# A change to a kernel

A Trainium2 kernel in Tile for eight cores. Each change is traced through the code before it is run; then its result is given, and at the end why.

## The inputs

From the reference program:

~~~python
kernel_name = 'mk_adj_resnorm_d2_adj_256_227f5c'
def setup_float32(seed: int = 0):
    np.random.seed(seed)
    _w = jnp.asarray
    def _rec_inputs():
        import jax
        import jax.numpy as jnp
        _gk = jax.random.key(0)
        x = -0.0003929 + 0.9999 * jax.random.normal(jax.random.fold_in(_gk, 1), (8, 2048, 256), jnp.float32)
        _w = (1.0 + jnp.arange(2048, dtype=jnp.float32)) ** -0.5
        _w = _w / _w.mean()
        _pij = jnp.clip(0.00195312 * _w[:, None] * _w[None, :], 0.0, 1.0)
        _a = jax.random.uniform(jax.random.fold_in(_gk, 2), (2048, 2048)) < _pij
        _a = jnp.logical_or(_a, jnp.swapaxes(_a, -1, -2))
        _a = jnp.logical_or(_a, jnp.eye(2048, dtype=bool))
        _af = _a.astype(jnp.float32)
        _af = _af * jax.random.uniform(jax.random.fold_in(_gk, 3), (2048, 2048), jnp.float32, 0.05, 1)
        adj = _af
        return x, adj
    x, adj = _rec_inputs()
    def _L0_gnn_setup():
        import jax, jax.numpy as jnp
        import numpy as np
        EPS = 1e-05
        def _batchnorm(x, gamma, beta):
            mu = jnp.mean(x, axis=0)
            var = jnp.var(x, axis=0)
            return (x - mu) * jax.lax.rsqrt(var + EPS) * gamma + beta
        key = jax.random.key(0)
        ks = jax.random.split(key, 4)
        b, n, d, h, o = (32, 2048, 256, 512, 256)
        features = jax.random.normal(ks[0], (b, n, d), dtype=jnp.float32)
        A = jax.random.uniform(ks[1], (n, n), dtype=jnp.float32)
        lim1 = float(np.sqrt(6.0 / (d + h)))
        W1 = jax.random.uniform(ks[2], (h, d), minval=-lim1, maxval=lim1, dtype=jnp.float32)
        b1 = jnp.zeros((h,), jnp.float32)
        lim2 = float(np.sqrt(6.0 / (h + o)))
        W2 = jax.random.uniform(ks[3], (o, h), minval=-lim2, maxval=lim2, dtype=jnp.float32)
        b2 = jnp.zeros((o,), jnp.float32)
        g1 = jnp.ones((h,), jnp.float32)
        be1 = jnp.zeros((h,), jnp.float32)
        g2 = jnp.ones((o,), jnp.float32)
        be2 = jnp.zeros((o,), jnp.float32)
        return {'features': features, 'A': A, 'W1': W1, 'b1': b1, 'g1': g1, 'be1': be1, 'W2': W2, 'b2': b2, 'g2': g2, 'be2': be2}
    _L0_gnn_all = _L0_gnn_setup()
    _L0_gnn_in = {k: v for k, v in _L0_gnn_all.items() if k in ('W1', 'b1', 'g1', 'be1', 'W2', 'b2', 'g2', 'be2', )}
    del _L0_gnn_all
    def _L1_gnn_setup():
        import jax, jax.numpy as jnp
        import numpy as np
        B, N, IN_DIM, OUT_DIM, H = (2, 4096, 256, 256, 4)
        HEAD_DIM = OUT_DIM // H
        EDGE_P = 0.01
        key = jax.random.key(0)
        k1, k2, k3 = jax.random.split(key, 3)
        h = jax.random.normal(k1, (B, N, IN_DIM), dtype=jnp.float32)
        W = jax.random.normal(k2, (IN_DIM, 3 * OUT_DIM), dtype=jnp.float32) / np.sqrt(IN_DIM)
        adj = (jax.random.uniform(k3, (N, N)) < EDGE_P).astype(jnp.float32)
        adj = jnp.maximum(adj, jnp.eye(N, dtype=jnp.float32))
        return {'h': h, 'W': W, 'adj': adj}
    _L1_gnn_all = _L1_gnn_setup()
    _L1_gnn_in = {k: v for k, v in _L1_gnn_all.items() if k in ('W', )}
    del _L1_gnn_all
    return {
        "x": x,
        "adj": adj,
        "L0_gnn_W1": _L0_gnn_in["W1"],
        "L0_gnn_b1": _L0_gnn_in["b1"],
        "L0_gnn_g1": _L0_gnn_in["g1"],
        "L0_gnn_be1": _L0_gnn_in["be1"],
        "L0_gnn_W2": _L0_gnn_in["W2"],
        "L0_gnn_b2": _L0_gnn_in["b2"],
        "L0_gnn_g2": _L0_gnn_in["g2"],
        "L0_gnn_be2": _L0_gnn_in["be2"],
        "L1_gnn_W": _L1_gnn_in["W"],
    }
def setup_inputs():
    return {k: jnp.asarray(v).astype(jnp.bfloat16) for k, v in setup_float32(0).items()}
~~~

## The kernel

This version passes the check below.

~~~python
import concourse.bass as bass
from concourse import mybir
FP = mybir.dt.float32
BF = mybir.dt.bfloat16
AF = mybir.ActivationFunctionType
ALU = mybir.AluOpType
AX = mybir.AxisListType
GROUPS = [list(range(8))]
EPS = 1e-5
N = 2048
D = 256
NT = 16
def input_shard_spec():
    return {}
def bc(ap, axis, shape):
    return ap.unsqueeze(axis).to_broadcast(shape)
def after(tc, inst, other, why):
    tc.add_manual_dep(inst.ins, other.ins.name,
                      mybir.DependencyInfo(mybir.DependencyClass.Sync, mybir.DependencyReason.DATA), reason=why)
def kernel(tc, ins, outs):
    nc = tc.nc
    V, S, G, T, SY = nc.vector, nc.scalar, nc.gpsimd, nc.tensor, nc.sync
    x, adj, out = ins["x"], ins["adj"], outs[0]
    W1, W2, W = ins["L0_gnn_W1"], ins["L0_gnn_W2"], ins["L1_gnn_W"]
    cpool = tc.alloc_tile_pool(name="const", bufs=1)
    early = tc.alloc_tile_pool(name="early", bufs=1)
    S.preload_act_table_set("natural_log_exp_and_others")
    pid = SY.partition_id()
    vpid = V.partition_id()
    sh = [early.tile([128, N], BF, name=f"sh{s}") for s in range(2)]
    adjv = adj.rearrange("(p r s) m -> p r s m", r=8, s=2)
    for s in range(2):
        SY.dma_start(out=sh[s][:], in_=adjv[:, bass.ds(pid, 1), s, :].rearrange("p r m -> p (r m)"))
    xb, xlds = [], []
    w1n = early.tile([128, 4, D], BF, name="w1n")
    w2n = early.tile([128, 2, 512], BF, name="w2n")
    wq = cpool.tile([128, 2, 768], BF, name="wq")
    gb1 = cpool.tile([128, 2, 4], BF, name="gb1")
    gb2 = cpool.tile([128, 2, 2], BF, name="gb2")
    for b in range(8):
        t = early.tile([128, NT, D], BF, name=f"x{b}")
        xlds.append(SY.dma_start(out=t[:], in_=x[b].rearrange("(p t) d -> p t d", t=NT)))
        xb.append(t)
        if b == 0:
            xlds.append(SY.dma_start(out=w1n[:], in_=W1.rearrange("(b p) d -> p b d", p=128)))
        if b == 1:
            xown = cpool.tile([128, 8, 2, D], BF, name="xown")
            xv = x.rearrange("b (p r s) d -> p b r (s d)", r=8, s=2)
            xlds.append(SY.dma_start(out=xown[:].rearrange("p b s d -> p b (s d)"),
                                     in_=xv[:, :, bass.ds(pid, 1), :].rearrange("p b r f -> p b (r f)")))
            xlds.append(SY.dma_start(out=w2n[:], in_=W2.rearrange("(b p) h -> p b h", p=128)))
        if b == 3:
            xlds.append(SY.dma_start(out=wq[:], in_=W.rearrange("(k p) c -> p k c", p=128)))
            for gb, nm in ((gb1, "1"), (gb2, "2")):
                for i, v in enumerate(("g", "be")):
                    xlds.append(SY.dma_start(out=gb[:, i, :], in_=ins[f"L0_gnn_{v}{nm}"].rearrange("(b p) -> p b", p=128)))
    for i in range(3, len(xlds)):
        after(tc, xlds[i], xlds[i - 2], "few loads in flight")
    idf = cpool.tile([128, 128], FP, name="idf")
    G.memset(idf[:], 1.0)
    G.affine_select(out=idf[:], in_=idf[:], compare_op=ALU.is_equal, fill=0.0, base=0,
                    pattern=[[-1, 128]], channel_multiplier=1)
    ones = cpool.tile([128, 128], BF, name="ones")
    epsc = cpool.tile([128, 1], FP, name="epsc")
    onec = cpool.tile([128, 1], FP, name="onec")
    idb = cpool.tile([128, 128], BF, name="idb")
    sel = {k: cpool.tile([8 * k, k], FP, name=f"sel{k}") for k in (16, 8, 4)}
    def select(k):
        V.tensor_reduce(out=sel[k][:], in_=idf[0:8 * k, 0:8 * k].rearrange("p (r k) -> p k r", k=k), axis=AX.X, op=ALU.add)
    mask = cpool.tile([128, NT, 256], BF, name="mask")
    ATs = early.tile([128, NT, 256], BF, name="ATs")
    w1t = early.tile([128, 2, 512], BF, name="w1t")
    w2t = early.tile([128, 4, D], BF, name="w2t")
    st1 = cpool.tile([128, 4, 4, 6], FP, name="st1")
    st2 = cpool.tile([128, 2, 4, 6], FP, name="st2")
    ps1 = tc.alloc_tile_pool(name="ps1", bufs=1, space=bass.MemoryType.PSUM)
    def warm(n):
        p = ps1.tile([128, 512], FP, name="warm", tag="w", bufs=3)
        for _ in range(n):
            T.matmul(p[:], lhsT=idb[:], rhs=sh[0][:, 0:512], start=True, stop=True)
    def gather_sum(pl, k, name, meanwhile=None):
        pt = ps1.tile([k, 128], FP, name=f"{name}_pt", tag="misc", bufs=2)
        T.transpose(pt[:], pl, idf[:])
        mine = cpool.tile([k, 128], FP, name=f"{name}_mine")
        V.tensor_copy(out=mine[:], in_=pt[:])
        every = cpool.tile([8 * k, 128], FP, name=f"{name}_every")
        with tc.collective(replica_groups=GROUPS, shared_outs=[every[:]], sems=1) as cc:
            (recv,) = cc.sems
            inc = cc.remote_dma_broadcast_einops(every[:], mine[:], remote_sem=recv, repeat="R p f -> S (R p) f")
            trig = cc.last_trigger
            cc.wait_inc(recv, inc, acquire=[every[:]])
        if meanwhile:
            meanwhile()
        tot = ps1.tile([128, k], FP, name=f"{name}_tot", tag="misc", bufs=2)
        T.matmul(tot[:], lhsT=every[:], rhs=sel[k][:], start=True, stop=True)
        return tot, trig
    shv = [sh[s][:].rearrange("q (p t) -> q t p", t=NT) for s in range(2)]
    rr = cpool.tile([128, 2, 3], FP, name="rr")
    dg = cpool.tile([128, 2, 128], FP, name="dg")
    rs = cpool.tile([128, 2], FP, name="rs")
    pl0 = cpool.tile([128, 16], FP, name="pl0")
    cs = ps1.tile([128, 2, 16], FP, name="cs", tag="misc", bufs=2)
    flips = {}
    def flip(q, s):
        if s == 0:
            flips[q] = ps1.tile([128, 4, 256], BF, name="trp", tag="w", bufs=3)
        for i in range(4):
            T.transpose(flips[q][:, i, s * 128:(s + 1) * 128], shv[s][:, 4 * q + i, :], idb[:])
        if s == 1:
            (S.copy if q == 1 else V.tensor_copy)(out=mask[:, 4 * q:4 * q + 4, :], in_=flips.pop(q)[:])
    def diag(s):
        V.scalar_tensor_tensor(
            out=dg[:, s, :],
            in0=sh[s][:].rearrange("q (p r u) -> q u r p", r=8, u=2)[:, s, bass.ds(vpid, 1), :].rearrange("q r p -> q (r p)"),
            scalar=-1.0, in1=idf[:], op0=ALU.mult, op1=ALU.mult)
        V.tensor_reduce(out=rr[:, s, 2:3], in_=dg[:, s, :], axis=AX.X, op=ALU.add)
    def flip_rest():
        for q in range(3):
            flip(q, 1)
        for x_ in range(2):
            flip(3, x_)
    with tc.manual_schedule(engines={mybir.EngineType.DVE, mybir.EngineType.PE, mybir.EngineType.Activation}):
        V.memset(ones[:], 1.0)
        V.memset(epsc[:], EPS)
        V.memset(onec[:], 1.0)
        V.memset(rr[:], 0.0)
        for s in range(2):
            for t in range(NT):
                T.matmul(cs[:, s, t:t + 1], lhsT=shv[s][:, t, :], rhs=ones[:, 0:1], start=True, stop=True)
            if s == 0:
                V.tensor_copy(out=idb[:], in_=idf[:])
                for q in range(3):
                    flip(q, 0)
        for s, cut in ((0, 1024), (1, 768)):
            n = (N - cut) // 256
            S.activation(ATs[:, 0:n, :].rearrange("p a b -> p (a b)"), sh[s][:, cut:], AF.Copy, accum_out=rr[:, s, 0:1])
            diag(s)
            V.tensor_reduce(out=rr[:, s, 1:2], in_=sh[s][:, 0:cut], axis=AX.X, op=ALU.add)
            if s == 0:
                select(16)
        V.tensor_reduce(out=pl0[:], in_=cs[:].rearrange("p s t -> p t s"), axis=AX.X, op=ALU.add)
        V.tensor_reduce(out=rs[:], in_=rr[:], axis=AX.X, op=ALU.add)
        V.tensor_tensor(out=pl0[:, bass.ds(vpid * 2, 2)], in0=pl0[:, bass.ds(vpid * 2, 2)], in1=rs[:], op=ALU.add)
        deg, trig = gather_sum(pl0[:], 16, "deg", flip_rest)
        warm(4)
        dinv = cpool.tile([128, 16], FP, name="dinv")
        S.activation(dinv[:], deg[:], AF.Ln, bias=onec[:])
        S.activation(dinv[:], dinv[:], AF.Exp, scale=-0.5)
        for t in range(NT):
            V.tensor_scalar(out=ATs[:, t, :], in0=mask[:, t, :], scalar1=dinv[:, t:t + 1], scalar2=None, op0=ALU.mult)
        down = cpool.tile([128, 2], FP, name="down")
        V.tensor_copy(out=down[:], in_=dinv[:, bass.ds(vpid * 2, 2)])
        dgi = cpool.tile([128, 2, 128], BF, name="dgi")
        for s in range(2):
            V.tensor_scalar(out=dgi[:, s, :], in0=idb[:], scalar1=down[:, s:s + 1], scalar2=None, op0=ALU.mult)
        dbp = ps1.tile([128, 256], FP, name="dbp", tag="misc", bufs=2)
        T.matmul(dbp[:], lhsT=ones[:], rhs=dgi[:].rearrange("p a b -> p (a b)"), start=True, stop=True)
        dbc = cpool.tile([128, 256], FP, name="dbc")
        V.tensor_copy(out=dbc[:], in_=dbp[:])
    for k in (8, 4):
        select(k)
        V.tensor_scalar(out=sel[k][:], in0=sel[k][:], scalar1=0.125, scalar2=None, op0=ALU.mult)
    for ld in xlds[2:5]:
        after(tc, ld, trig, "the exchange goes ahead of the bulk loads")
    def turn_weights():
        for b in range(4):
            p = ps1.tile([128, 2, 128], BF, name="wtp", tag="w", bufs=3)
            for k in range(2):
                T.transpose(p[:, k, :], w1n[:, b, k * 128:(k + 1) * 128], idb[:])
            S.copy(out=w1t[:, :, b * 128:(b + 1) * 128], in_=p[:])
        for b in range(2):
            p = ps1.tile([128, 4, 128], BF, name="wtp2", tag="w", bufs=3)
            for k in range(4):
                T.transpose(p[:, k, :], w2n[:, b, k * 128:(k + 1) * 128], idb[:])
            S.copy(out=w2t[:, :, b * 128:(b + 1) * 128], in_=p[:])
    h, oT = [], []
    for c in range(4):
        if c == 0:
            deg_done = tc.manual_schedule(engines={mybir.EngineType.PE, mybir.EngineType.Activation})
            deg_done.__enter__()
        agg = early.tile([128, 2, 2, 256], BF, name="agg", tag="agg", bufs=2)
        for bb in range(2):
            b = 2 * c + bb
            p = ps1.tile([128, 2, 256], FP, name="aggp", tag="z", bufs=3)
            for d in range(2):
                for t in range(NT):
                    T.matmul(p[:, d, :], lhsT=xb[b][:, t, d * 128:(d + 1) * 128], rhs=ATs[:, t, :], start=(t == 0), stop=False)
                for s in range(2):
                    T.matmul(p[:, d, s * 128:(s + 1) * 128], lhsT=xown[:, b, s, d * 128:(d + 1) * 128], rhs=dgi[:, s, :],
                             start=False, stop=(s == 1))
            V.tensor_tensor(out=agg[:, :, bb, :], in0=p[:], in1=bc(dbc[:], 1, [128, 2, 256]), op=ALU.mult)
        if c == 0:
            turn_weights()
            deg_done.__exit__(None, None, None)
        h.append(early.tile([128, 4, 512], BF, name=f"h{c}"))
        for hb in range(4):
            p = ps1.tile([128, 512], FP, name="hp", tag="w", bufs=3)
            for k in range(2):
                T.matmul(p[:], lhsT=w1t[:, k, hb * 128:(hb + 1) * 128], rhs=agg[:, k, :, :].rearrange("p a b -> p (a b)"),
                         start=(k == 0), stop=(k == 1))
            bst = V.bn_stats(out=st1[:, hb, c, :], in_=p[:])
            S.copy(out=h[c][:, hb, :], in_=p[:])
        if c == 1:
            m01 = V.tensor_scalar(out=mask[:], in0=mask[:], scalar1=0.0, scalar2=None, op0=ALU.not_equal)
            after(tc, m01, bst, "not ahead of the scaling")
    def bn_coeffs(st, nb, gb, name, pre):
        mv = cpool.tile([128, nb, 2], FP, name=f"{name}_mv")
        for b in range(nb):
            V.bn_aggr(out=mv[:, b, :], in_=st[:, b, :, :])
        pl = cpool.tile([128, 2, nb], FP, name=f"{name}_pl")
        V.tensor_copy(out=pl[:, 0, :], in_=mv[:, :, 0])
        V.tensor_tensor(out=pl[:, 1, :], in0=mv[:, :, 0], in1=mv[:, :, 0], op=ALU.mult)
        V.tensor_tensor(out=pl[:, 1, :], in0=pl[:, 1, :], in1=mv[:, :, 1], op=ALU.add)
        warm(pre)
        tot, _ = gather_sum(pl[:].rearrange("p a b -> p (a b)"), 2 * nb, name, lambda: warm(4))
        warm(8)
        sq = cpool.tile([128, nb], FP, name=f"{name}_sq")
        S.activation(sq[:], tot[:, 0:nb], AF.Square)
        var = cpool.tile([128, nb], FP, name=f"{name}_var")
        V.tensor_tensor(out=var[:], in0=tot[:, nb:2 * nb], in1=sq[:], op=ALU.subtract)
        sc = cpool.tile([128, nb], FP, name=f"{name}_sc")
        S.activation(sc[:], var[:], AF.Ln, bias=epsc[:])
        S.activation(sc[:], sc[:], AF.Exp, scale=-0.5)
        V.tensor_tensor(out=sc[:], in0=sc[:], in1=gb[:, 0, :], op=ALU.mult)
        sf = cpool.tile([128, nb], FP, name=f"{name}_sf")
        V.tensor_tensor(out=sf[:], in0=tot[:, 0:nb], in1=sc[:], op=ALU.mult)
        V.tensor_tensor(out=sf[:], in0=gb[:, 1, :], in1=sf[:], op=ALU.subtract)
        return sc, sf
    with tc.manual_schedule(engines={mybir.EngineType.PE}):
        sc1, sf1 = bn_coeffs(st1, 4, gb1, "bn1", 4)
        for c in range(4):
            for b in range(4):
                if b % 2 == 0:
                    S.activation(h[c][:, b, :], h[c][:, b, :], AF.Relu, bias=sf1[:, b:b + 1], scale=sc1[:, b:b + 1])
                else:
                    V.tensor_scalar(out=h[c][:, b, :], in0=h[c][:, b, :], scalar1=sc1[:, b:b + 1], scalar2=sf1[:, b:b + 1],
                                    op0=ALU.mult, op1=ALU.add)
                    V.tensor_scalar(out=h[c][:, b, :], in0=h[c][:, b, :], scalar1=0.0, scalar2=None, op0=ALU.max)
            oT.append(cpool.tile([128, 2, 512], BF, name=f"oT{c}"))
            for o in range(2):
                p = ps1.tile([128, 512], FP, name="op", tag="w", bufs=3)
                for k in range(4):
                    T.matmul(p[:], lhsT=w2t[:, k, o * 128:(o + 1) * 128], rhs=h[c][:, k, :], start=(k == 0), stop=(k == 3))
                V.bn_stats(out=st2[:, o, c, :], in_=p[:])
                S.copy(out=oT[c][:, o, :], in_=p[:])
        FIRST, LEAD = 2, 3
        zs = {}
        def skip(g, pool, tag):
            zs[g] = pool.tile([128, 2, 256], FP, name="z", tag=tag, bufs=2 if tag == "p" else 3)
            T.matmul(zs[g][:], lhsT=idb[:], rhs=xown[:, g, :, :], start=True, stop=False)
        for g in range(LEAD):
            skip(g, ps1, "z")
        sc2, sf2 = bn_coeffs(st2, 2, gb2, "bn2", 1)
    ds = cpool.tile([128, 2, 128], BF, name="ds")
    dt_ = cpool.tile([128, 2, 128], BF, name="dt")
    for o in range(2):
        V.tensor_scalar(out=ds[:, o, :], in0=idb[:], scalar1=sc2[:, o:o + 1], scalar2=None, op0=ALU.mult)
        V.tensor_scalar(out=dt_[:, o, :], in0=idb[:], scalar1=sf2[:, o:o + 1], scalar2=None, op0=ALU.mult)
    qt, kvs = [], []
    for g in range(8):
        qt.append(cpool.tile([128, 2, 256], BF, name=f"q{g}"))
        kv = cpool.tile([128, 1032], BF, name=f"kvs{g}")
        G.memset(kv[:, 512:1032], 1.0)
        kvs.append(kv)
    early.release()
    x1 = xown
    late = tc.alloc_tile_pool(name="late", bufs=1, reuse_waits="tile")
    work = tc.alloc_tile_pool(name="work", bufs=2)
    def stats(z, n, nm):
        st = work.tile([128, n, 6], FP, name=f"{nm}st")
        mv = work.tile([128, n, 2], FP, name=f"{nm}mv")
        for i in range(n):
            V.bn_stats(out=st[:, i, :], in_=z[:, i, :])
            V.bn_aggr(out=mv[:, i, :], in_=st[:, i, :])
        return mv
    def rstd(mv, n, nm):
        r = work.tile([128, n], FP, name=f"{nm}r")
        S.activation(r[:], mv[:, :, 1], AF.Ln, bias=epsc[:])
        S.activation(r[:], r[:], AF.Exp, scale=-0.5)
        return r
    def normalise(E, z, mv, r, dst, n):
        for i in range(n):
            E.tensor_scalar(out=dst[:, i, :], in0=z[:, i, :], scalar1=mv[:, i, 0:1], scalar2=r[:, i:i + 1],
                            op0=ALU.subtract, op1=ALU.mult)
    KVR = 5
    def exchange(g, pieces):
        every = late.tile([128, 8, 1032], BF, name="kvr", tag="kvr", bufs=KVR)
        with tc.collective(replica_groups=GROUPS, shared_outs=[every[:]], sems=len(pieces)) as cc:
            incs = [cc.remote_dma_broadcast_einops(every[:, :, a:b], kvs[g][:, a:b], remote_sem=sem, repeat="R p f -> S p R f")
                    for sem, (a, b) in zip(cc.sems, pieces)]
            for sem, inc, (a, b) in zip(cc.sems, incs, pieces):
                cc.wait_inc(sem, inc, acquire=[every[:, :, a:b]])
        return every
    kvr = {}
    half = cpool.tile([128, 2], FP, name="half")
    V.memset(half[:], -0.5)
    def run(pieces):
        for _ in pieces:
            pass
    def rows(g):
        z = zs[g]
        T.matmul(z[:], lhsT=ones[:], rhs=bc(dt_[:].rearrange("p a b -> p (a b)"), 1, [128, 2, 256]), start=False, stop=False)
        yield
        for i in range(2):
            col = (g % 2) * 256 + i * 128
            for o in range(2):
                T.matmul(z[:, i, o * 128:(o + 1) * 128], lhsT=oT[g // 2][:, o, col:col + 128], rhs=ds[:, o, :],
                         start=False, stop=(i == 1 and o == 1))
        mv = stats(z, 2, "ln1")
        normalise(V, z, mv, rstd(mv, 2, "ln1"), x1[:, g, :, :], 2)
        yield
    xts = {}
    def turn(g, pool, tag):
        tp = pool.tile([128, 2, 256], BF, name="tp", tag=tag, bufs=2 if tag == "p" else 3)
        for i in range(2):
            for k in range(2):
                T.transpose(tp[:, k, i * 128:(i + 1) * 128], x1[:, g, i, k * 128:(k + 1) * 128], idb[:])
        xts[g] = work.tile([128, 2, 256], BF, name="xt")
        V.tensor_copy(out=xts[g][:], in_=tp[:])
        yield
    def keys(g, pool, tag):
        xt = xts[g]
        kk = pool.tile([128, 2, 256], FP, name="kk", tag=tag, bufs=2 if tag == "p" else 3)
        for a in range(2):
            for k in range(2):
                T.matmul(kk[:, a, :], lhsT=wq[:, k, 256 + a * 128:256 + (a + 1) * 128], rhs=xt[:, k, :],
                         start=(k == 0), stop=(k == 1))
            yield
        S.copy(out=kvs[g][:, 0:512], in_=kk[:].rearrange("p a n -> p (a n)"))
        vp = pool.tile([128, 2, 256], FP, name="vp", tag=tag, bufs=2 if tag == "p" else 3)
        for i in range(2):
            for k in range(2):
                T.matmul(vp[:, i, :], lhsT=xt[:, k, i * 128:(i + 1) * 128], rhs=wq[:, k, 512:768], start=(k == 0), stop=(k == 1))
            yield
        (V.tensor_copy if g % 2 == 0 or g >= FIRST else S.copy)(
            out=kvs[g][:, 512:1032].rearrange("p (i h d) -> p i h d", i=2, h=4)[:, :, :, 0:64],
            in_=vp[:].rearrange("p i (h d) -> p i h d", h=4))
        kvr[g] = exchange(g, [(0, 512), (512, 1032)] if g == 0 else [(0, 1032)])
    def queries(g, pool, tag):
        xt = xts.pop(g)
        qp = pool.tile([128, 2, 256], FP, name="qp", tag=tag, bufs=2 if tag == "p" else 3)
        for a in range(2):
            for k in range(2):
                T.matmul(qp[:, a, :], lhsT=wq[:, k, a * 128:(a + 1) * 128], rhs=xt[:, k, :], start=(k == 0), stop=(k == 1))
            yield
        S.copy(out=qt[g][:], in_=qp[:])
    with tc.manual_schedule(engines={mybir.EngineType.PE, mybir.EngineType.Pool}):
        for g in range(LEAD):
            run(rows(g))
        run(turn(0, ps1, "w"))
        run(keys(0, ps1, "w"))
        run(queries(0, ps1, "w"))
        run(turn(1, ps1, "w"))
        run(keys(1, ps1, "w"))
        run(queries(1, ps1, "w"))
    ps1.release()
    pss = tc.alloc_tile_pool(name="pss", bufs=2, space=bass.MemoryType.PSUM, reuse_waits="tile")
    psp = tc.alloc_tile_pool(name="psp", bufs=2, space=bass.MemoryType.PSUM, reuse_waits="tile")
    psa = tc.alloc_tile_pool(name="psa", bufs=1, space=bass.MemoryType.PSUM, reuse_waits="tile")
    accs, pms = {}, {}
    rc = cpool.tile([128, 8, 2, 4], FP, name="rc")
    WHOLE, HALVES = [0, 1], ([0], [1])
    HEADS = [(2 * b + a, a, slice(64 * b, 64 * b + 64)) for a in range(2) for b in range(2)]
    def scores(g, ii, n, shift=None):
        js, c0, w = ([n], 0, 256) if len(ii) == 2 else ([2 * n, 2 * n + 1], ii[0] * 128, 128)
        s = pss.tile([128, 4, len(js), w], FP, name="s", tag="s")
        for x_, j in enumerate(js):
            for sl, a, half_ in HEADS:
                k0 = a * 256 + (j % 2) * 128
                T.matmul(s[:, sl, x_, :], lhsT=kvr[g][half_, j // 2, k0:k0 + 128], rhs=qt[g][half_, a, c0:c0 + w],
                         start=True, stop=(shift is None))
                if shift is not None:
                    r0 = half_.start
                    T.matmul(s[:, sl, x_, :], lhsT=idb[r0:r0 + 4, r0 + sl:r0 + sl + 1].to_broadcast([4, 128]),
                             rhs=shift[r0:r0 + 4, c0:c0 + w], start=False, stop=True)
        e = work.tile([128, 4, len(js), w], BF, name="e", tag="e", bufs=3)
        S.activation(e[:], s[:], AF.Exp, scale=0.125)
        pm = work.tile([128, 4, len(js), w], BF, name="pm", tag="pm", bufs=6)
        V.tensor_tensor(out=pm[:], in0=e[:], in1=bc(mask[:, js[0]:js[-1] + 1, c0:c0 + w], 1, [128, 4, len(js), w]), op=ALU.mult)
        pms[g, ii[0], n] = js, pm
    def values(g, ii, n):
        js, pm = pms.pop((g, ii[0], n))
        if n == 0:
            accs[g, ii[0]] = [psa.tile([128, 4, 65], FP, name="acc", tag=f"acc{i}") for i in ii]
        for x_, j in enumerate(js):
            for i in ii:
                c0 = 0 if len(ii) == 1 else i * 128
                for hh in range(4):
                    v0 = 512 + (j % 2) * 260 + hh * 65
                    T.matmul(accs[g, ii[0]][i - ii[0]][:, hh, :], lhsT=pm[:, 2 * (hh % 2) + hh // 2, x_, c0:c0 + 128],
                             rhs=kvr[g][:, j // 2, v0:v0 + 65], start=(j == 0 and hh == 0), stop=(j == NT - 1),
                             skip_group_check=True)
    outv = out.rearrange("b (p r s) d -> b p r (s d)", r=8, s=2)
    def finish(g, ii, quick, flags):
        n, i0 = len(ii), ii[0]
        z = work.tile([128, n, 256], FP, name="z2", tag="z2", bufs=3)
        for i, a in enumerate(accs.pop((g, i0))):
            V.reciprocal(out=rc[:, g, i0 + i, :], in_=a[:, :, 64])
            V.tensor_tensor(out=z[:, i, :].rearrange("p (h d) -> p h d", h=4), in0=a[:, :, 0:64],
                            in1=bc(rc[:, g, i0 + i, :], 2, [128, 4, 64]), op=ALU.mult)
        V.tensor_tensor(out=z[:], in0=z[:], in1=x1[:, g, i0:i0 + n, :], op=ALU.add)
        w = n * 256 + 2 * flags
        y = work.tile([128, w], BF, name="y", tag="y")
        mv = stats(z, n, "ln2")
        yv = y[:, 0:n * 256].rearrange("p (s d) -> p s d", s=n)
        if quick == 1:
            r = rstd(mv, n, "ln2")
            if flags:
                safe(y[:, n * 256:w])
            normalise(V, z, mv, r, yv, n)
        else:
            r = work.tile([128, n], FP, name="ln2p")
            G.tensor_scalar(out=r[:], in0=mv[:, :, 1], scalar1=EPS, scalar2=None, op0=ALU.add)
            G.tensor_tensor(out=r[:], in0=r[:], in1=half[:, 0:n], op=ALU.pow)
            normalise(V if quick == 0 else G, z, mv, r, yv, n)
        every = late.tile([128, 8, w], BF, name="yr", tag="yr" if n == 2 else "yh", bufs=2)
        with tc.collective(replica_groups=GROUPS, shared_outs=[every[:]], sems=1) as cc:
            (recv,) = cc.sems
            inc = cc.remote_dma_broadcast_einops(every[:], y[:], remote_sem=recv, repeat="R p f -> S p R f")
            cc.wait_inc(recv, inc, acquire=[every[:]])
        SY.dma_start(out=outv[g][:, :, i0 * 256:(i0 + n) * 256], in_=every[:, :, 0:n * 256])
        return every
    def safe(dst):
        lo = work.tile([128, 64], FP, name="lo")
        flat = rc[:].rearrange("p g i h -> p (g i h)")
        V.tensor_scalar(out=lo[:], in0=flat, scalar1=1e-30, scalar2=None, op0=ALU.is_ge)
        hi = work.tile([128, 64], FP, name="hi")
        V.tensor_scalar(out=hi[:], in0=flat, scalar1=1e20, scalar2=None, op0=ALU.is_le)
        V.tensor_tensor(out=lo[:], in0=lo[:], in1=hi[:], op=ALU.mult)
        V.tensor_reduce(out=dst[:, 0:1], in_=lo[:], axis=AX.X, op=ALU.min)
        V.tensor_copy(out=dst[:, 1:2], in_=dst[:, 0:1])
    steps = [(g, WHOLE, n) for g in range(7) for n in range(NT)] + [(7, ii, n) for ii in HALVES for n in range(8)]
    waiting = []
    def drain(lag):
        last = None
        while len(waiting) > lag:
            g, ii, n = waiting.pop(0)
            values(g, ii, n)
            if n == (15 if len(ii) == 2 else 7):
                last = finish(g, ii, ii[0] if len(ii) == 1 else -1, ii == [1])
        return last
    def later(g):
        if g >= LEAD:
            skip(g, psp, "p")
            yield from rows(g)
            for _ in range(6):
                yield
        yield from turn(g, psp, "p")
        for _ in range(2):
            yield
        yield from keys(g, psp, "p")
        run(queries(g, psp, "p"))
        yield
    def lag(ii, n):
        if len(ii) == 1:
            return (3, 3, 3, 4, 5, 4, 3, 2)[n]
        return 3 if n < 3 or n > 11 else 4 if n == 3 or n > 8 else 5
    todo = (piece for g in range(FIRST, 8) for piece in later(g))
    with tc.manual_schedule(engines={mybir.EngineType.PE, mybir.EngineType.Pool}):
        for g, ii, n in steps:
            scores(g, ii, n)
            waiting.append((g, ii, n))
            next(todo, None)
            drain(lag(ii, n))
        last = drain(0)
    flag = work.tile([128, 1], BF, name="flag")
    V.tensor_reduce(out=flag[:], in_=last[:, :, 256], axis=AX.X, op=ALU.min)
    cnt = psa.tile([1, 1], FP, name="cnt", tag="acc0")
    T.matmul(cnt[:], lhsT=flag[:], rhs=ones[:, 0:1], start=True, stop=True)
    unsafe = work.tile([1, 1], mybir.dt.int32, name="unsafe")
    V.tensor_scalar(out=unsafe[:], in0=cnt[:], scalar1=127.5, scalar2=None, op0=ALU.is_lt)
    redo = nc.values_load(unsafe[0:1, 0:1], min_val=0, max_val=1)
    with tc.If(redo > 0):
        fb = tc.alloc_tile_pool(name="fb", bufs=1)
        for g in range(8):
            kvr[g] = exchange(g, [(0, 1032)])
            shift = fb.tile([68, 2, 128], BF, name="shift", tag="shift", bufs=1)
            for i in range(2):
                pen = late.tile([128, 8, 256], BF, name="pen", tag="yr", bufs=2)
                for j in range(NT):
                    p = pss.tile([128, 128], BF, name="pent", tag="s")
                    T.transpose(p[:], mask[:, j, i * 128:(i + 1) * 128], idb[:])
                    V.tensor_scalar(out=pen[:, j // 2, (j % 2) * 128:(j % 2) * 128 + 128], in0=p[:], scalar1=1.0, scalar2=3e38,
                                    op0=ALU.subtract, op1=ALU.mult)
                m = fb.tile([128, 4, 8], FP, name="m", tag="m", bufs=2)
                for r in range(8):
                    s = pss.tile([128, 4, 256], FP, name="sm", tag="s")
                    for sl, a, half_ in HEADS:
                        T.matmul(s[:, sl, :], lhsT=qt[g][half_, a, i * 128:(i + 1) * 128],
                                 rhs=kvr[g][half_, r, a * 256:a * 256 + 256], start=True, stop=True)
                    for a in range(2):
                        sm = fb.tile([128, 2, 256], FP, name="smm", tag="smm", bufs=1)
                        V.tensor_tensor(out=sm[:], in0=s[:, 2 * a:2 * a + 2, :], in1=bc(pen[:, r, :], 1, [128, 2, 256]), op=ALU.add)
                        V.tensor_reduce(out=m[:, 2 * a:2 * a + 2, r], in_=sm[:], axis=AX.X, op=ALU.max)
                mx = fb.tile([128, 4], FP, name="mx", tag="mx", bufs=2)
                V.tensor_reduce(out=mx[:], in_=m[:], axis=AX.X, op=ALU.max)
                p = pss.tile([4, 128], FP, name="mt", tag="s")
                T.transpose(p[:], mx[:], idf[:])
                for r0 in (0, 64):
                    V.tensor_scalar(out=shift[r0:r0 + 4, i, :], in0=p[:], scalar1=-1.0, scalar2=None, op0=ALU.mult)
            for j in range(NT):
                scores(g, WHOLE, j, shift[:].rearrange("h i n -> h (i n)"))
                values(g, WHOLE, j)
            finish(g, WHOLE, 1, False)
        fb.release()
    for p in (psa, psp, pss, work, late, cpool):
        p.release()
~~~

## The check

Each version is built for the chip and then run in the instruction-level simulator with its race detector on. The run must end, and the outputs must be finite and agree with the reference within bounds. A version can fail by a data race, a semaphore race, a deadlock, NaN or inf, wrong values, a read of memory that it has not written, or a refusal by the build. The simulator fills memory that was never written with NaN and refuses most reads of bytes that still belong to an earlier tile. Tile gives a tile its slot at its first write; tiles of one tag take their slots in the order in which the code first writes them, while other ready work may be reordered; a deadlock over slots is found when the kernel is built. The race detector takes semaphore waits and drains, with what follows from them, as order. Queue order serves between TensorE's matmuls and transposes, except in the row-tile case below; on another engine it does not order a compute instruction's write after an earlier compute instruction's read, whatever the distance. It also counts as data races, when nothing orders them, two engines on one PSUM bank and 32-partition quadrant, reads included; two matmuls from different row tiles of one tiling mode into one bank and quadrant; and two Pool instructions in which different Q7 cores both read or both write the same 16 partitions, the cores being counted from each operand's start partition. A wait on an engine's compute instruction covers its earlier compute instructions. Most reads of SBUF or PSUM bytes last written under another tensor's name are refused, padding included.

## Change 1, to the kernel above

~~~diff
--- before.py
+++ after.py
@@ -396,39 +396,44 @@
         z = work.tile([128, n, 256], FP, name="z2", tag="z2", bufs=3)
         for i, a in enumerate(accs.pop((g, i0))):
             V.reciprocal(out=rc[:, g, i0 + i, :], in_=a[:, :, 64])
-            V.tensor_tensor(out=z[:, i, :].rearrange("p (h d) -> p h d", h=4), in0=a[:, :, 0:64],
-                            in1=bc(rc[:, g, i0 + i, :], 2, [128, 4, 64]), op=ALU.mult)
-        V.tensor_tensor(out=z[:], in0=z[:], in1=x1[:, g, i0:i0 + n, :], op=ALU.add)
-        w = n * 256 + 2 * flags
-        y = work.tile([128, w], BF, name="y", tag="y")
+            for hh in range(4):
+                cols = slice(hh * 64, hh * 64 + 64)
+                V.scalar_tensor_tensor(out=z[:, i, cols], in0=a[:, hh, 0:64], scalar=rc[:, g, i0 + i, hh:hh + 1],
+                                       in1=x1[:, g, i0 + i, cols], op0=ALU.mult, op1=ALU.add)
+        w = n * 256 + 6 * flags
+        y = ylast if flags else work.tile([128, w], BF, name="y", tag="y")
         mv = stats(z, n, "ln2")
         yv = y[:, 0:n * 256].rearrange("p (s d) -> p s d", s=n)
         if quick == 1:
             r = rstd(mv, n, "ln2")
             if flags:
-                safe(y[:, n * 256:w])
+                near(G, rc[:, 7, 1, :], y[:, 258:262])
             normalise(V, z, mv, r, yv, n)
         else:
             r = work.tile([128, n], FP, name="ln2p")
             G.tensor_scalar(out=r[:], in0=mv[:, :, 1], scalar1=EPS, scalar2=None, op0=ALU.add)
             G.tensor_tensor(out=r[:], in0=r[:], in1=half[:, 0:n], op=ALU.pow)
-            normalise(V if quick == 0 else G, z, mv, r, yv, n)
+            normalise(G, z, mv, r, yv, n)
         every = late.tile([128, 8, w], BF, name="yr", tag="yr" if n == 2 else "yh", bufs=2)
         with tc.collective(replica_groups=GROUPS, shared_outs=[every[:]], sems=1) as cc:
             (recv,) = cc.sems
             inc = cc.remote_dma_broadcast_einops(every[:], y[:], remote_sem=recv, repeat="R p f -> S p R f")
             cc.wait_inc(recv, inc, acquire=[every[:]])
         SY.dma_start(out=outv[g][:, :, i0 * 256:(i0 + n) * 256], in_=every[:, :, 0:n * 256])
+        if quick == 0:
+            safe()
         return every
-    def safe(dst):
-        lo = work.tile([128, 64], FP, name="lo")
-        flat = rc[:].rearrange("p g i h -> p (g i h)")
-        V.tensor_scalar(out=lo[:], in0=flat, scalar1=1e-30, scalar2=None, op0=ALU.is_ge)
-        hi = work.tile([128, 64], FP, name="hi")
-        V.tensor_scalar(out=hi[:], in0=flat, scalar1=1e20, scalar2=None, op0=ALU.is_le)
-        V.tensor_tensor(out=lo[:], in0=lo[:], in1=hi[:], op=ALU.mult)
-        V.tensor_reduce(out=dst[:, 0:1], in_=lo[:], axis=AX.X, op=ALU.min)
-        V.tensor_copy(out=dst[:, 1:2], in_=dst[:, 0:1])
+    ylast = cpool.tile([128, 262], BF, name="ylast")
+    def near(E, sums, dst):
+        n = sums.shape[-1]
+        c = work.tile([128, n], FP, name=f"near{n}")
+        E.tensor_scalar(out=c[:], in0=sums, scalar1=1e-30, scalar2=1e20, op0=ALU.max, op1=ALU.min)
+        E.tensor_tensor(out=dst, in0=c[:], in1=sums, op=ALU.is_equal)
+    def safe():
+        ok = work.tile([128, 60], FP, name="ok")
+        near(V, rc[:].rearrange("p g i h -> p (g i h)")[:, 0:60], ok[:])
+        V.tensor_reduce(out=ylast[:, 256:257], in_=ok[:], axis=AX.X, op=ALU.min)
+        V.tensor_copy(out=ylast[:, 257:258], in_=ylast[:, 256:257])
     steps = [(g, WHOLE, n) for g in range(7) for n in range(NT)] + [(7, ii, n) for ii in HALVES for n in range(8)]
     waiting = []
     def drain(lag):
@@ -450,21 +455,28 @@
             yield
         yield from keys(g, psp, "p")
         run(queries(g, psp, "p"))
-        yield
+        for _ in range(3):
+            yield
     def lag(ii, n):
         if len(ii) == 1:
             return (3, 3, 3, 4, 5, 4, 3, 2)[n]
         return 3 if n < 3 or n > 11 else 4 if n == 3 or n > 8 else 5
     todo = (piece for g in range(FIRST, 8) for piece in later(g))
     with tc.manual_schedule(engines={mybir.EngineType.PE, mybir.EngineType.Pool}):
-        for g, ii, n in steps:
+        for g, ii, n in steps[:-8]:
             scores(g, ii, n)
             waiting.append((g, ii, n))
             next(todo, None)
             drain(lag(ii, n))
+    with tc.manual_schedule(engines={mybir.EngineType.PE, mybir.EngineType.Pool, mybir.EngineType.DVE,
+                                     mybir.EngineType.Activation}):
+        for g, ii, n in steps[-8:]:
+            scores(g, ii, n)
+            waiting.append((g, ii, n))
+            drain(lag(ii, n))
         last = drain(0)
     flag = work.tile([128, 1], BF, name="flag")
-    V.tensor_reduce(out=flag[:], in_=last[:, :, 256], axis=AX.X, op=ALU.min)
+    V.tensor_reduce(out=flag[:], in_=last[:, :, 256:262], axis=AX.XY, op=ALU.min)
     cnt = psa.tile([1, 1], FP, name="cnt", tag="acc0")
     T.matmul(cnt[:], lhsT=flag[:], rhs=ones[:, 0:1], start=True, stop=True)
     unsafe = work.tile([1, 1], mybir.dt.int32, name="unsafe")
~~~

### Trace

1. The hunks in order.
 - `finish` loses two `tensor_tensor` calls per tile and gains `scalar_tensor_tensor` per head: PSUM `acc`, `rc`, `x1`, `z2`.
 - `w` becomes `n * 256 + 6 * flags`, and `y` becomes `ylast` when flags is set.
 - `safe(y[...])` becomes `near(G, rc[:, 7, 1, :], y[:, 258:262])`.
 - The `quick == 0` normalise moves from V to G.
 - `safe()` runs after the output DMA when `quick == 0`.
 - New: `ylast` in `cpool`, `near`, a new `safe`, and tags `near4`, `near60` and `ok`.
 - `later` ends with three yields in place of one.
 - The last eight steps move to a second manual block that adds DVE and Activation and has no `next(todo, None)`.
 - The flag reduce takes columns 256:262 over `AX.XY`.

2. Head-wise arithmetic. For i=0, hh=0: `in0=a[:, 0, 0:64]` is fp32 PSUM, `scalar=rc[:, g, i0, 0:1]` is an SBUF [128,1] pointer and `in1=x1[:, g, i0, 0:64]` is bf16 SBUF. For hh=3 the columns are 192:256. Could two PSUM inputs meet on VectorE? Only `a` lies in PSUM; the Trainium skill's PSUM page allows one such tensor input. The result is a·rc + x1, the same formula as the removed pair. The four column slices cover 256 columns of `z`, so `stats` reads nothing unwritten. `rc` is written by the reciprocal just above; the dependency is on a tracked tile, so Tile places the wait.

3. Columns of `ylast`. Its shape is [128,262], and for ii=[1] w = 256+6 = 262. Who writes each part before the remote send? Columns 0:256 come from `normalise(V, z, mv, r, yv, n)`, 256:257 from the reduce in `safe`, 257:258 from the copy, and 258:262 from Pool through `near`. `safe` is called in `finish(7, [0], 0, False)`, which precedes `finish(7, [1], 1, True)`. All 262 columns are therefore written under the one name. The names `ylast`, `near` and `safe` are bound before the first `finish` executes.

4. Does `safe` read an `rc` entry that is not yet written? The flat index is g*8 + i*4 + h. Groups 0 to 6 give 0..55, and group 7 with i=0 gives 56..59. The slice `[:, 0:60]` stops exactly there, and `finish(7,[0])` wrote 56..59 before its `safe()`. The remaining four are `rc[:, 7, 1, :]`, which Pool reads after DVE's reciprocal. Closed by the flat index.

5. Legality and values of `near`. On Pool, `tensor_scalar` with max then min, and `tensor_tensor` with is_equal, touch only SBUF: `rc`, `c` and `y`. The output begins at byte 516, a multiple of 2 for bf16. Both Pool instructions and the later Pool work start at partition 0, so each Q7 core keeps its own 16 partitions. A value in range equals its clamped form and gives 1.0; inf clamps to 1e20 and gives 0. DVE writes 256:258 and Pool 258:262, which are disjoint, and the send depends on both writers.

6. Moving `normalise` for ii=[0] to G: `z` is SBUF fp32, `mv` and `r` are [128,1] SBUF columns, and the output is bf16 in a `y` slot. Nothing is in PSUM. `r` was written by Pool over the same partitions, core for core.

7. Does the `todo` generator run dry before the block that no longer advances it? Group 2 yields 1 (turn) + 2 + 4 (keys) + 3 = 10. Groups 3 to 7 yield 2 (rows) + 6 + 1 + 2 + 4 + 3 = 18 each. The total is 100 yields, so call 101 exhausts it. `steps[:-8]` has 112 + 8 = 120 calls, so nothing is lost.

8. Are `kvr[g]` and `qt[g]` in place in time? The exchange in `keys` runs on the call after its last yield. For g=2 that is call 8 (step 7), needed at step 32. For g=3 it is call 10+16 = 26, needed at step 48. For g=5 it is call 62, needed at 80; for g=7, call 98 (step 97), needed at step 112. `queries` runs in the same call. `kvr` has five slots: `kvr[7]` takes the slot of `kvr[2]`, whose last values come at about step 51. The later yields make that easier.

9. Second manual block: can DVE or ACT in program order wait in a circle? At its start `waiting` holds [0] n=6 and 7, since the previous lag was 2. Trip n=0 (lag 3) holds 3 and pops none. Trip n=1 pops [0]6. Trip n=2 pops [0]7 and finishes [0], after its scores were issued; DVE waits for PE values that come earlier in PE order. `safe` needs no remote result. At n=4 (lag 5) five remain, and at n=5 six are held, which equals `pm` bufs=6. The slot for the seventh needs a pop already made. `s` has two slots, freed by the Exp of an earlier trip. Accumulators use `acc0` for [0] and `acc1` for [1], in separate tiles. Each wait points backward in program order.

10. The final reduce. `drain(0)` pops n=6 and 7 of [1] and returns the tile with w=262. `last[:, :, 256:262]` is [128,8,6], so XY reduces to [128,1]; the minimum stays 0 or 1 in bf16, with no accumulation. The `yh` tag now holds 262-wide tiles in both slots: 2·8·262·2 = 8384 bytes against 8256. Every column arrives with the broadcast, and `wait_inc` acquires the whole tile. The fallback calls `finish(g, WHOLE, 1, False)`, which takes the `work` tile with w=512 and skips `near` and `safe`.

11. Space. `ylast` adds about 544 bytes, and the removed `lo`/`hi` roughly pay for the `ok` and `near` tags. `late` is 82560 + 16384 + 8384 = 107328 bytes; `cpool` is near 60 KB and `work` near 30 KB. The sum, about 198 to 201 KB, stays well under about 208 KiB, the fallback pool included.

12. Weighing. No fault was found. The riskiest new access is the send of `ylast`, assembled by two engines over two `finish` calls; it closes because `if quick == 0: safe()` precedes the second call and the columns add up to 262. The remaining doubt lies in the wider manual block, whose waits all point backward. A pass is forecast.

Verdict before the run: it passes the check (chance of passing: 82 in 100).

### Result

The version was refused by the build.

~~~text
AssertionError: tensor_tensor on nc.gpsimd: is_equal with in0 dt.float32, in1 dt.float32 and out dt.bfloat16 has no Pool-engine datapath: with a floating-point out the Pool engine runs only pow, or add, subtract and mult on floating-point inputs (neuron-cc: NCC_IBIR766 "the Pool engine only supports pow/add/subtract/mult for float TensorTensor", or NCC_IXCG966 / NCC_IXCG083 when in0 is a 32- or 64-bit integer); use nc.vector.tensor_tensor
~~~

## Trying a fix

The message names a `tensor_tensor` on `nc.gpsimd` with `is_equal`, both inputs float32 and the output bfloat16; with a floating-point output Pool runs only pow, add, subtract and mult there. In `near` that is `E.tensor_tensor(out=dst, in0=c[:], in1=sums, op=ALU.is_equal)`. `c` and `rc` are float32 and `ylast` is bfloat16. The call in `safe` passes V and has a float32 output; `near(G, rc[:, 7, 1, :], y[:, 258:262])`, new in the change, is the only one that passes G. Step 5 checked memory, alignment and partitions, but not whether Pool has the operation. A repair can run the comparison on an engine that has it. Passing V keeps the 0 or 1 flags and the split of 60 and 4 entries, where a subtraction on Pool would alter what the final minimum means. The other Pool `tensor_tensor` uses pow, which is allowed.

~~~diff
--- before.py
+++ after.py
@@ -408,5 +408,5 @@
             r = rstd(mv, n, "ln2")
             if flags:
-                near(G, rc[:, 7, 1, :], y[:, 258:262])
+                near(V, rc[:, 7, 1, :], y[:, 258:262])
             normalise(V, z, mv, r, yv, n)
         else:
~~~

Both calls of `near` now use VectorE, as the message asks, and the last four flags still land in columns 258:262 before the send. The two moved instructions sit in DVE's program order after the reciprocals that they read and before `normalise`, so no circular wait arises. Tiles and bytes are unchanged. The doubt left is a later fault that the refusal hid, in the wider manual block or the reduce over `AX.XY`; both recount cleanly. Chance of passing: 85 in 100.

The patched version passed the check.

The pass confirms that the refusal is gone and that the wider manual block and the reduce over `AX.XY`, which it had hidden, meet the check; the patched version was not run on a chip. The patch cures the fault. It gives up Pool's share of the range test: the clamp moves to VectorE too, though the message refused only the compare. Keeping the clamp on Pool and moving the compare alone was another place to mend.

## Why change 1 failed

The deciding rule comes from the message: what Pool may run as a `tensor_tensor` depends on the operation together with the dtypes, so an operand that lies in SBUF and is aligned is not yet legal there. Before the change the old `safe` made its whole range test with V instructions, and the kernel's one Pool `tensor_tensor` was the `ALU.pow`, which the rule permits.

On a chip. The build refuses this version, so no program exists and nothing reaches a chip.

The trace in hindsight. Step 5 went wrong. It listed "`tensor_scalar` with max then min, and `tensor_tensor` with is_equal" and closed their legality on "touch only SBUF". Memory and alignment were checked; whether Pool has the operation for these dtypes was assumed.

The printed code showed that a `tensor_tensor` compare was new on this engine. That made is_equal on G an unproven operation that deserved an open doubt.

Step 10 is loose on one point: only the tile for [1] is 262 wide, and the one for [0] is 256 wide in a slot sized to the larger; its byte count holds. Step 1 miscounts: of the two removed `tensor_tensor` lines only the multiply ran once per accumulator tile, and the add of `x1` ran once per `finish`; nothing rests on that. Step 12's "No fault was found" rests on step 5. Its remaining doubt, the wider manual block, proved harmless in the run of the patched version.

To carry over. When a helper takes the engine as a parameter, check each instruction's operation and dtypes for every engine passed in: a Pool `tensor_tensor` with a floating-point output has only pow, or add, subtract and mult on floating-point inputs, so such a comparison belongs on VectorE.
